# A change to a kernel

A Trainium2 kernel in raw Bass. Each change is traced through the code before it is run; then its result is given, and at the end why.

## The inputs

From the reference program:

~~~python
kernel_name = 'mk_recurrent_d2_jaxref_r8_93f330'
~~~

The reference program's inputs, by name, type and shape:

~~~text
L0_attn_x: float32 [32, 256, 128]
L0_attn_ln1_g: float32 [2, 128]
L0_attn_ln1_b: float32 [2, 128]
L0_attn_ln2_g: float32 [2, 128]
L0_attn_ln2_b: float32 [2, 128]
L0_attn_wq: float32 [2, 128, 128]
L0_attn_bq: float32 [2, 128]
L0_attn_wk: float32 [2, 128, 128]
L0_attn_bk: float32 [2, 128]
L0_attn_wv: float32 [2, 128, 128]
L0_attn_bv: float32 [2, 128]
L0_attn_wo: float32 [2, 128, 128]
L0_attn_w1: float32 [2, 128, 512]
L0_attn_b1: float32 [2, 512]
L0_attn_w2: float32 [2, 512, 128]
L0_ffn_router_w: float32 [64, 128]
L0_ffn_w_gate: float32 [64, 128, 96]
L0_ffn_w_up: float32 [64, 128, 96]
L0_ffn_w_down: float32 [64, 96, 128]
L0_ffn_ws_gate_up: float32 [128, 192]
L0_ffn_ws_down: float32 [96, 128]
L1_attn_Wq: float32 [128, 128]
L1_attn_bq: float32 [128]
L1_attn_Wk: float32 [2, 128, 128]
L1_attn_bk: float32 [2, 128]
L1_attn_Wv: float32 [2, 128, 128]
L1_attn_bv: float32 [2, 128]
L1_attn_Wo: float32 [128, 128]
L1_attn_bo: float32 [128]
L1_attn_ln_g: float32 [128]
L1_attn_ln_b: float32 [128]
L1_ffn_gate_w: float32 [128, 32]
L1_ffn_shared_gate_w: float32 [128, 256]
L1_ffn_shared_up_w: float32 [128, 256]
L1_ffn_shared_down_w: float32 [256, 128]
L1_ffn_routed_gate_w: float32 [32, 128, 256]
L1_ffn_routed_up_w: float32 [32, 128, 256]
L1_ffn_routed_down_w: float32 [32, 256, 128]
~~~

## The kernel

This version passes the check below. Parts that the changes do not touch are left out, as marked.

~~~python
from contextlib import ExitStack
import concourse.bass as bass
from concourse import mybir
F32 = mybir.dt.float32
BF16 = mybir.dt.bfloat16
I32 = mybir.dt.int32
U32 = mybir.dt.uint32
ALU = mybir.AluOpType
ACT = mybir.ActivationFunctionType
X_AXIS = mybir.AxisListType.X
P = 128
C = 128
B = 32
S = 256
TOK = B * S
NT = TOK // P
# ... lines 17 to 24 left out
E1, F1 = 32, 256
# ... lines 26 to 29 left out
SORTED_TILES = NT + E1
IN_FLIGHT = 4
PER_LOAD = 2
# ... lines 33 to 37 left out
C_ID, C_BLK, C_TRI, C_IOTA, C_TOKV, C_ONE, C_P = 0, 128, 256, 384, 416, 480, 608
C_TILE = 609
NCST = C_TILE + SORTED_TILES
def mixed_layers(nc, x, w0, cols, rows, rot, cst, ws, wsd, we0, wd0, w1, we1, out):
# ... lines 42 to 46 left out
    srt = nc.dram_tensor("srt", (SORTED_TILES * P, C), F32, kind="Internal").ap()
    ysd = nc.dram_tensor("ysd", (SORTED_TILES * P, C), F32, kind="Internal").ap()
# ... lines 49 to 51 left out
    srt_t, ys_t, out_t = tiled(srt), tiled(ysd), tiled(out)
    ctx = ExitStack()
    with ctx:
        def sb(name, shape, dt=F32):
            return ctx.enter_context(nc.sbuf_tensor(name, shape, dt))
        def sem(name):
            return ctx.enter_context(nc.semaphore(name))
        def sems(stage, names):
            return {n: sem(f"{stage}_{n}") for n in names}
        ps = ctx.enter_context(nc.psum_tensor("ps", [P, 8, 512], F32))
# ... lines 62 to 67 left out
        WE1 = big[:, :].rearrange("p (e f) -> p e f", e=E1)
# ... lines 69 to 90 left out
        CST = sb("CST", [P, NCST])
# ... lines 92 to 103 left out
        qk = sb("qk", [P, 2, 2, S])
# ... lines 105 to 107 left out
        att = sb("att", [P, 2, TPU, C])
# ... lines 109 to 118 left out
        ident = CST[:, C_ID:C_ID + P]
# ... lines 120 to 123 left out
        ld_small, ld_w, ld_late, zeroed = sem("ld_small"), sem("ld_w"), sem("ld_late"), sem("zeroed")
        in_sem = [sem(f"s1_xin{g}") for g in range(2)]
        zero = early([P, C])
        with nc.Block() as block:
            @block.sync
            def _(sp):
# ... lines 130 to 136 left out
            def _(act):
# ... lines 138 to 141 left out
            def _(pool):
# ... lines 143 to 147 left out
            def _(dve):
# ... lines 149 to 157 left out
        layer_sems = sems("layer", LAYER)
        norm_sems = sems("norm", ["stats0", "rstd0", "xn", "xnTp", "xnT"])
        norm_bufs = (st, mv, ve, rs)
        def rstd_step(pool, s, u, g, ready, done, bufs=norm_bufs):
            _, mv, ve, rs = bufs
# ... lines 163 to 166 left out
        def stats_step(dve, g, src, done, bufs=norm_bufs):
            st, mv, _, _ = bufs
# ... lines 169 to 174 left out
        def norm_step(dve, g, src, dst, done, bufs=norm_bufs):
            _, mv, _, rs = bufs
# ... lines 177 to 187 left out
        def layer_tensor(pe, s, i, l, after_att, after_wo, after_norm2, after_hidden, after_y, score_free, first,
# ... lines 189 to 230 left out
            for g in range(2):
                u = 2 * n0 + g
                pe.wait_ge(s["att"], u + 1)
# ... lines 234 to 259 left out
            for g in range(2):
                u = 2 * n0 + g
                pe.wait_ge(s["hT"], u + 1)
# ... lines 263 to 277 left out
        def layer_scalar(act, s, i, l, before_norm2):
# ... lines 279 to 295 left out
            for g in range(2):
# ... lines 297 to 301 left out
                last.then_inc(s["hT"], 1)
# ... lines 303 to 310 left out
        def layer_vector(dve, s, i, l, unit_src, before_hidden, ahead, after_y, after_probs=None):
# ... lines 312 to 335 left out
            for g in range(2):
                dve.wait_ge(s["pv"], 2 * n0 + g + 1)
                dve.tensor_tensor(att[:, g, :, :].rearrange("p t (h d) -> p (t h) d", h=HEADS),
                                  bank(g, Q)[:, 0:S].rearrange("p (a d) -> p a d", d=DH),
                                  rsm[:, g, :, :].rearrange("p t h -> p (t h)").unsqueeze(2)
                                  .to_broadcast([P, TPU * HEADS, DH]), ALU.mult).then_inc(s["att"], 1)
# ... lines 342 to 371 left out
        def stage1():
            s = dict(layer_sems)
            s.update(norm_sems)
            s.update(sems("s1", ["logits", "lg", "lmax", "lexp", "wrow", "key",
                                    "keyTp", "keyT", "gu", "sg", "hs", "down", "ff"]))
            xn_out = [sem(f"s1_xn_out{g}") for g in range(2)]
            w_out = [sem(f"s1_w_out{g}") for g in range(2)]
            ff_out = [sem(f"s1_ff_out{g}") for g in range(2)]
            with nc.Block() as block:
                @block.sync
                def _(sp):
                    sp.dma_start(srt_t, zero[:, :].unsqueeze(1).to_broadcast([P, SORTED_TILES, C])).then_inc(zeroed, 16)
                    def turn(i, last):
                        for g in range(2):
                            u = 2 * i + g
                            sp.wait_ge(s["xn"], u + 1)
                            if not last:
                                sp.dma_start(xin[:, g, :, :], x_t[:, tiles(i + 1, g), :]).then_inc(in_sem[g], 16)
                            sp.dma_start(xw_t[:, tiles(i, g), 0:C], z0[:, g, :, :]).then_inc(xn_out[g], 16)
                        for g in range(2):
                            u = 2 * i + g
                            sp.wait_ge(s["wrow"], u + 1)
                            sp.dma_start(xw_t[:, tiles(i, g), C:XW], wr[:, g, :, :]).then_inc(w_out[g], 16)
                        for g in range(2):
                            u = 2 * i + g
                            sp.wait_ge(s["ff"], u + 1)
                            sp.dma_start(ffn0_t[:, tiles(i, g), :], ff[:, g, :, :]).then_inc(ff_out[g], 16)
# ... lines 399 to 408 left out
                def _(pool):
                    def ahead(i):
# ... lines 411 to 413 left out
                    def turn(i, last):
                        for g in range(2):
                            rstd_step(pool, s, 2 * i + g, g, "stats2", "rstd2")
                        if not last:
                            ahead(i + 1)
# ... lines 419 to 423 left out
                def _(pe):
                    def turn_rows(i, first=False):
                        if not first:
                            pe.wait_ge(s["keyT"], i)
                        for g in range(2):
                            pe.wait_ge(s["xn"], 2 * i + g + 1)
                            transpose_unit(pe, g, T, 0, z0, s["xnTp"])
                    def ahead(i):
# ... lines 432 to 439 left out
                    def turn(i, first, final):
# ... lines 441 to 447 left out
                        def shared(g):
# ... lines 449 to 452 left out
                            last.then_inc(s["gu"], 1)
                        def shared_down():
                            for g in range(2):
# ... lines 456 to 459 left out
                                last.then_inc(s["down"], 1)
                            key_transposes()
                        layer_tensor(pe, s, i, 0, after_att=shared, after_wo=lambda: None,
# ... lines 463 to 466 left out
                                     first=first)
# ... lines 468 to 474 left out
                def _(act):
                    def ahead(i):
                        for g in range(2):
                            act.wait_ge(s["xnTp"], 2 * i + g + 1)
                            act.activation(xnT[:, g, :], bank(g, T)[:, 0:S], ACT.Copy).then_inc(s["xnT"], 1)
                        front_scalar(act, s, i, 0)
                    def turn(i, final):
                        def silu():
                            act.wait_ge(s["lmax"], i + 1)
                            for g in range(2):
                                for t in range(TPU):
                                    last = act.activation(ex[:, g, t, :], lg[:, g, t, :], ACT.Exp,
                                                          bias=nl[:, g, t:t + 1])
                            last.then_inc(s["lexp"], 1)
                            for g in range(2):
                                act.wait_ge(s["gu"], 2 * i + g + 1)
                                act.activation(hs[:, g, :], bank(g, S0)[0:F0, 0:S], ACT.Silu).then_inc(s["sg"], 1)
                        layer_scalar(act, s, i, 0, before_norm2=silu)
                        if not final:
                            ahead(i + 1)
# ... lines 495 to 499 left out
                def _(dve):
# ... lines 501 to 517 left out
                    def turn(i, final):
# ... lines 519 to 552 left out
                        def ahead():
                            if not final:
                                stats(i + 1)
                            for g in range(2):
                                dve.wait_ge(s["down"], 2 * i + g + 1)
# ... lines 558 to 560 left out
                            dve.tensor_copy(keys[:, bass.ds(S * i, S)], bank(1, T)[:, S:2 * S]).then_inc(s["keyT"], 1)
# ... lines 562 to 582 left out
        def pick():
            lst = early([P, CAP])
            both = early([E0, 2 * CAP])
# ... lines 586 to 589 left out
            halves, moved, firsts, turned = sem("p_halves"), sem("p_moved"), sem("p_firsts"), sem("p_turned")
            with nc.Block() as block:
                @block.gpsimd
                def _(pool):
# ... lines 594 to 597 left out
                def _(sp):
                    sp.wait_ge(halves, 1)
                    sp.dma_start(both[:, CAP:2 * CAP], lst[E0:P, :]).then_inc(moved, 16)
                    sp.wait_ge(moved, 16)
                @block.tensor
                def _(pe):
                    pe.wait_ge(firsts, 1)
                    pe.transpose(bank(0, T)[0:CAP, 0:E0], fin[:, :], ident[0:E0, 0:E0]).then_inc(turned, 1)
                @block.vector
                def _(dve):
# ... lines 608 to 616 left out
                    dve.tensor_copy(both[:, 0:CAP], lst[0:E0, :]).then_inc(halves, 1)
# ... lines 618 to 621 left out
                    dve.wait_ge(turned, 1)
# ... lines 623 to 641 left out
        def stage2():
            s = dict(layer_sems)
            s.update(sems("s2", ["xeTp", "xeT", "eg", "es", "eh", "ehTp", "ehT", "ey", "ye", "idx"]))
            we_in = sem("s2_we_in")
            rows_in = [sem(f"s2_rows_in{j}") for j in range(EPT)]
            added = sem("s2_added")
            with nc.Block() as block:
                @block.sync
                def _(sp):
# ... lines 651 to 661 left out
                def _(pool):
# ... lines 663 to 666 left out
                    def ahead(i):
# ... lines 668 to 676 left out
                    def turn(i, first, final):
                        pool.wait_ge(s["idx"], i + 1)
                        carry_wait(EPT - 1)
                        for j in range(EPT):
                            if not first:
                                scatter(i - 1, j)
                            pool.indirect_dma_start(out=xe[:, j, :], out_offset=None, in_=xw[:, :],
                                                    in_offset=bass.IndirectOffsetOnAxis(ap=gi[:, j:j + 1], axis=0),
                                                    bounds_check=TOK - 1).then_inc(rows_in[j], 16)
                            if not first:
                                scattered(i - 1, j)
                                if j < EPT - 1:
                                    carry_wait(j)
                        for g in range(2):
                            rstd_step(pool, s, B + 2 * i + g, g, "stats2", "rstd2")
                        if not final:
                            ahead(i + 1)
# ... lines 694 to 703 left out
                def _(pe):
                    def turn(i, first, final):
                        def experts(part, units=(0, 1)):
                            for g in units:
                                u = 2 * i + g
                                for j in range(EG):
                                    n = EG * g + j
                                    if part == 0:
                                        pe.wait_ge(rows_in[n], 16 * (i + 1))
                                        last = pe.matmul(bank(g, S0)[:, j * CAP:(j + 1) * CAP], xe[:, n, 0:C],
                                                         ident[0:CAP, 0:CAP], start=True, stop=True)
                                    if part == 1:
                                        if j == 0:
                                            pe.wait_ge(s["xeT"], u + 1)
                                            pe.wait_ge(we_in, 32 * (i + 1))
                                        last = pe.matmul(bank(g, S1)[0:CAP, j * S:j * S + 2 * F0], xeT[:, n, :],
                                                         wg[:, n, :], start=True, stop=True)
                                    if part == 2:
                                        last = pe.matmul(bank(g, T)[0:F0, j * CAP:(j + 1) * CAP], he[:, n, :],
                                                         ident[0:CAP, 0:CAP], start=True, stop=True)
                                    if part == 3:
                                        last = pe.matmul(bank(g, S0)[0:CAP, j * C:(j + 1) * C], heT[:, n, :],
                                                         wdn[:, n, :], start=True, stop=True)
                                last.then_inc(s[("xeTp", "eg", "ehTp", "ey")[part]], 1)
                        def after_y():
                            for g in range(2):
                                pe.wait_ge(s["ehT"], 2 * i + g + 1)
                            if not final:
                                front_tensor(pe, s, i + 1, 1)
                            experts(3)
                        layer_tensor(pe, s, i, 1, after_att=lambda g: experts(0, (g,)), after_wo=lambda: experts(1),
                                     after_norm2=lambda: None, after_hidden=lambda: experts(2), after_y=after_y,
                                     hidden_free=s["eh"], first=False,
                                     score_free=lambda g: None if first else pe.wait_ge(s["ye"], 2 * i + g - 1))
# ... lines 738 to 743 left out
                def _(act):
                    def turn(i, final):
                        def rows():
                            for g in range(2):
                                act.wait_ge(s["xeTp"], 2 * i + g + 1)
                                act.activation(xeT[:, EG * g:EG * (g + 1), :].rearrange("p j c -> p (j c)"),
                                               bank(g, S0)[:, 0:EG * CAP], ACT.Copy).then_inc(s["xeT"], 1)
                        def silu():
                            for g in range(2):
                                act.wait_ge(s["eg"], 2 * i + g + 1)
                                act.activation(he[:, EG * g:EG * (g + 1), :],
                                               bank(g, S1)[0:CAP, :].rearrange("p (j f) -> p j f", j=EG)[:, :, 0:F0],
                                               ACT.Silu).then_inc(s["es"], 1)
                        layer_scalar(act, s, i, 1, before_norm2=lambda: (rows(), silu()))
                        if not final:
                            front_scalar(act, s, i + 1, 1)
# ... lines 760 to 764 left out
                def _(dve):
                    def from_x(i, g, t):
                        return X[:, TPU * i + HT * g + t, :]
                    def turn(i, final):
                        def hidden():
                            for g in range(2):
                                e = slice(EG * g, EG * (g + 1))
                                dve.wait_ge(s["es"], 2 * i + g + 1)
                                dve.tensor_tensor(he[:, e, :],
                                                  bank(g, S1)[0:CAP, :].rearrange("p (j f) -> p j f", j=EG)
                                                  [:, :, F0:2 * F0], he[:, e, :], ALU.mult).then_inc(s["eh"], 1)
# ... lines 776 to 779 left out
                        def weighted():
# ... lines 781 to 789 left out
                            dve.tensor_copy(si[:, :], sidx[:, bass.ds(EPT * i, EPT)]).then_inc(s["idx"], 1)
                        layer_vector(dve, s, i, 1, lambda i, g: X[:, tiles(i, g), :], before_hidden=hidden, after_y=weighted,
                                     ahead=lambda: None if final else front_vector(dve, s, i + 1, 1, from_x))
# ... lines 793 to 801 left out
        TE = sb("TE", [1, SORTED_TILES], I32)
        cum = sb("cum", [P, 2, E1], BF16)
        def stage3():
            s = dict(norm_sems)
            s.update(sems("s3", ["gsil", "x1", "proj", "biased", "silu", "sq", "n2",
# ... lines 807 to 841 left out
            in_x = [sem(f"s3_in_x{g}") for g in range(2)]
            in_g = [sem(f"s3_in_g{g}") for g in range(2)]
            o_x1 = [sem(f"s3_o_x1{g}") for g in range(2)]
            o_xs = [sem(f"s3_o_xs{g}") for g in range(2)]
            o_sh = [sem(f"s3_o_sh{g}") for g in range(2)]
            we1_in = sem("s3_we1")
            ls, lb = (COL[:, DEPTH * NCOL + n:DEPTH * NCOL + n + 1] for n in range(2))
            with nc.Block() as block:
                @block.sync
                def _(sp):
                    def load(i, g):
                        sp.dma_start(xin3[:, g, :, :], x_t[:, tiles(i, g), :]).then_inc(in_x[g], 16)
                        sp.dma_start(gin[:, g, :, :], ffn0_t[:, tiles(i, g), :]).then_inc(in_g[g], 16)
                    n_w = E1 * 768 // HALF
                    def turn(i, last):
                        for g in range(2):
                            sp.wait_ge(s["x1"], 2 * i + g + 1)
                            if not last:
                                load(i + 1, g)
                            sp.dma_start(x1_t[:, tiles(i, g), :], x1b[:, g, :, :]).then_inc(o_x1[g], 16)
                        sp.dma_start(big[:, bass.ds(n_w * i, n_w)], we1[:, bass.ds(n_w * i, n_w)]).then_inc(we1_in, 16)
                        for g in range(2):
                            sp.wait_ge(s["xs"], 2 * i + g + 1)
                            sp.dma_start(xs_t[:, tiles(i, g), :], xsb[:, g, :, :]).then_inc(o_xs[g], 16)
                        for g in range(2):
                            sp.wait_ge(s["sh"], 2 * i + g + 1)
                            sp.dma_start(sh_t[:, tiles(i, g), :], shb[:, g, :, :]).then_inc(o_sh[g], 16)
# ... lines 869 to 879 left out
                def _(pool):
# ... lines 881 to 883 left out
                    def ahead(i):
# ... lines 885 to 892 left out
                    def turn(i, final):
                        for g in range(2):
                            u = 2 * i + g
                            pool.wait_ge(s["oh"], u + 1)
                            pool.tensor_tensor(ct[:, g, :], oh[:, g, 0, :], oh[:, g, 1, :], ALU.add)
                            pool.drain()
                            if g == 1:
                                pool.wait_ge(s["rank"], 2 * i + 1)
                            pool.tensor_tensor(cum[:, 1 - g, :], cum[:, g, :], ct[:, g, :], ALU.add)\
                                .then_inc(s["cum"], 1)
                        if not final:
                            ahead(i + 1)
                        for g in range(2):
                            rstd_step(pool, s, 2 * i + g, g, "stats2", "rstd2")
# ... lines 907 to 911 left out
                def _(pe):
                    def ahead(i):
# ... lines 914 to 916 left out
                    def turn(i, first, final):
                        for g in range(2):
                            for t in range(TPU):
                                xt = xnT3[:, g, t * P:(t + 1) * P]
# ... lines 921 to 925 left out
                                last = pe.matmul(bank(g, T)[:, S + t * E1:S + (t + 1) * E1], xt,
                                                 W1[:, W_GATE:W_GATE + E1], start=True, stop=True)
                            last.then_inc(s["proj"], 1)
                        for g in range(2):
# ... lines 930 to 935 left out
                            last.then_inc(s["gu"], 1)
                            pe.wait_ge(s["oh"], u + 1)
                            pe.wait_ge(s["cum"], u + 1)
                            for t in range(TPU):
                                r = bank(g, T)[:, RANKS + t * E1:RANKS + (t + 1) * E1]
# ... lines 941 to 945 left out
                        for g in range(2):
# ... lines 947 to 954 left out
                            for t in range(TPU):
                                last = pe.transpose(bank(g, T)[:, t * P:(t + 1) * P], qkp[g][:, t, 0:C], ident)
                            last.then_inc(s["qTp"], 1)
                        for g in range(2):
# ... lines 959 to 965 left out
                            last.then_inc(s["down"], 1)
# ... lines 967 to 973 left out
                        if not final:
                            ahead(i + 1)
# ... lines 976 to 986 left out
                    ahead(0)
# ... lines 988 to 990 left out
                    with pe.Fori(1, HALF - 1) as i:
# ... lines 992 to 994 left out
                def _(act):
# ... lines 996 to 1000 left out
                    def rows(i):
                        for g in range(2):
                            act.wait_ge(s["xnTp"], B + 2 * i + g + 1)
                            act.activation(xnT3[:, g, :], bank(g, T)[:, 0:S], ACT.Copy).then_inc(s["xnT"], 1)
                    def turn(i, final):
                        for g in range(2):
                            act.wait_ge(s["biased"], 2 * i + g + 1)
                            act.activation(qkp[g][:, :, :], qkp[g][:, :, :], ACT.Silu).then_inc(s["silu"], 1)
# ... lines 1009 to 1015 left out
                        for g in range(2):
                            act.wait_ge(s["gu"], 2 * i + g + 1)
                            act.activation(hid[g], bank(g, S0), ACT.Silu).then_inc(s["sgate"], 1)
                        if not final:
# ... lines 1020 to 1022 left out
                        for g in range(2):
                            act.wait_ge(s["qTp"], 2 * i + g + 1)
                            act.activation(qT[:, g, :], bank(g, T)[:, 0:S], ACT.Copy).then_inc(s["qT"], 1)
# ... lines 1026 to 1031 left out
                        for g in range(2):
                            act.wait_ge(s["down"], 2 * i + g + 1)
                            act.activation(shb[:, g, :, :].rearrange("p t c -> p (t c)"), bank(g, S0)[:, 0:S], ACT.Copy)\
                               .then_inc(s["sh"], 1)
                        if not final:
                            rows(i + 1)
# ... lines 1038 to 1044 left out
                    rows(0)
                    with act.Fori(0, HALF - 1) as i:
# ... lines 1047 to 1049 left out
                def _(dve):
# ... lines 1051 to 1058 left out
                    def turn(i, final):
                        for g in range(2):
# ... lines 1061 to 1072 left out
                            dve.tensor_copy(lg1[:, g, :, :].rearrange("p t e -> p (t e)"),
                                            bank(g, T)[:, S:S + TPU * E1]).then_inc(s["lg"], 1)
# ... lines 1075 to 1084 left out
                            for t in range(TPU):
                                last = dve.tensor_scalar(oh[:, g, t, :], CST[:, C_IOTA:C_IOTA + E1], ei[:, g, t:t + 1],
# ... lines 1087 to 1093 left out
                        for g in range(2):
                            dve.wait_ge(s["rank"], 2 * i + g + 1)
                            for t in range(TPU):
                                dve.scalar_tensor_tensor(junk[:, g, t, :], bank(g, T)[:, RANKS + t * E1:RANKS + (t + 1) * E1],
                                                                1.0, oh[:, g, t, :], ALU.mult, ALU.mult,
# ... lines 1099 to 1103 left out
                        for g in range(2):
# ... lines 1105 to 1107 left out
                            dve.scalar_tensor_tensor(f, f, 0.5, rn[:, g, :].unsqueeze(2).to_broadcast([P, NG, LD]),
                                                     ALU.add, ALU.mult).then_inc(s["kn"], 1)
                        for g in range(2):
                            dve.wait_ge(s["sgate"], 2 * i + g + 1)
                            dve.tensor_tensor(hid[g], bank(g, S1), hid[g], ALU.mult).then_inc(s["hmul"], 1)
                        for g in range(2):
                            dve.wait_ge(s["states"], 2 * i + g + 1)
                            dve.tensor_tensor(st0[g], bank(g, Q)[:, 0:C], CST[:, C_BLK:C_BLK + C], ALU.mult)
                            dve.drain()
                            dve.tensor_tensor(stt_[g], bank(g, Q)[:, C:2 * C], st0[g], ALU.mult).then_inc(s["state"], 1)
                        for g in range(2):
                            dve.tensor_copy(RNK[:, tiles(i, g)], rk[:, g, :])
                        for g in range(2):
                            dve.wait_ge(s["tanh"], 2 * i + g + 1)
                            dve.tensor_scalar(sc[:, g, :], th[:, g, :], 0.5, 0.5, ALU.mult, ALU.add).then_inc(s["sc"], 1)
                        if not final:
# ... lines 1124 to 1127 left out
                        if not final:
# ... lines 1129 to 1141 left out
                    with dve.Fori(0, HALF - 1) as i:
# ... lines 1143 to 1145 left out
        def place():
            placed = [sem(f"pl_placed{b}") for b in range(2)]
            loaded = [sem(f"pl_loaded{b}") for b in range(2)]
            counted, slots, started = sem("pl_counted"), sem("pl_slots"), sem("pl_started")
            cnt = late([P, E1])
            ci = sb("ci", [P, E1], I32)
            nt = late([P, E1])
            end = late([P, E1])
            off = late([P, E1])
            eq = pr[:, :, :, :, :].rearrange("p g a b c -> p (g a b c)")[:, 0:NT * E1].rearrange("p (t e) -> p t e", e=E1)
# ... lines 1156 to 1161 left out
            pairs = NT // (2 * n_b)
            with nc.Block() as block:
                @block.tensor
                def _(pe):
                    pe.matmul(bank(0, T)[:, 0:E1], ONES[:, :], cum[:, 0, :], start=True, stop=True).then_inc(counted, 1)
                @block.vector
                def _(dve):
                    dve.memset(zb[:, :], 0.0)
                    dve.wait_ge(counted, 1)
                    dve.tensor_scalar(ci[:, :], bank(0, T)[:, 0:E1], float(P - 1), None, ALU.add)
# ... lines 1172 to 1176 left out
                    dve.tensor_tensor_scan(end[:, :], nt[:, :], CST[:, C_ONE:C_ONE + E1], 0.0, ALU.add, ALU.mult)
# ... lines 1178 to 1180 left out
                    dve.tensor_scalar(off[:, :], off[:, :], float(P), None, ALU.mult)
                    dve.tensor_tensor(eq, EID[:, :].unsqueeze(2).to_broadcast([P, NT, E1]),
                                      CST[:, C_IOTA:C_IOTA + E1].unsqueeze(1).to_broadcast([P, NT, E1]), ALU.is_equal)
                    dve.drain()
                    dve.tensor_tensor(eq, eq, off[:, :].unsqueeze(1).to_broadcast([P, NT, E1]), ALU.mult)
                    dve.drain()
                    dve.tensor_reduce(sl[:, :], eq, X_AXIS, ALU.add)
                    dve.drain()
                    dve.tensor_tensor(SLOT[:, :], sl[:, :], RNK[:, :], ALU.add)
                    dve.drain()
                    for b in range(2):
                        dve.tensor_copy(ix[b][:, :], SLOT[:, n_b * b:n_b * (b + 1)]).then_inc(slots, 1)
                    te = pT[0:1, :, :, :, :].rearrange("p g a b c -> p (g a b c)")
                    for h in range(3):
                        n = SORTED_TILES // 3
                        part = te[:, 0:n * E1].rearrange("p (t e) -> p t e", e=E1)
                        t0 = C_TILE + h * n
                        dve.tensor_tensor(part, end[0:1, :].unsqueeze(1).to_broadcast([1, n, E1]),
                                          CST[0:1, t0:t0 + n].unsqueeze(2).to_broadcast([1, n, E1]), ALU.is_le)
                        dve.drain()
                        dve.tensor_reduce(tef[:, h * n:(h + 1) * n], part, X_AXIS, ALU.add)
                        dve.drain()
                    dve.tensor_scalar(TE[:, :], tef[:, :], float(E1 - 1), None, ALU.min)
                    with dve.Fori(1, pairs) as j:
                        for b in range(2):
                            dve.wait_ge(started, 2 * j + b - 1)
                            dve.wait_ge(placed[b], 16 * n_b * j)
                            dve.tensor_tensor(ix[b][:, :], SLOT[:, bass.ds(n_b * (2 * j + b), n_b)], zb[:, :], ALU.add)\
                               .then_inc(slots, 1)
                @block.sync
                def _(sp):
                    def load(j, b):
                        sp.dma_start(xb[b], xs_t[:, bass.ds(n_b * (2 * j + b), n_b), :]).then_inc(loaded[b], 16)
                    for b in range(2):
                        load(0, b)
                    with sp.Fori(0, pairs - 1) as j:
                        for b in range(2):
                            sp.wait_ge(placed[b], 16 * n_b * (j + 1))
                            load(j + 1, b)
                    for b in range(2):
                        sp.wait_ge(placed[b], 16 * n_b * pairs)
                @block.gpsimd
                def _(pool):
                    def scatter(j, b):
                        pool.wait_ge(loaded[b], 16 * (j + 1))
                        pool.wait_ge(slots, 2 * j + b + 1)
                        pool.tensor_tensor(carrier1[:, b:b + 1], carrier1[:, 2:3], carrier1[:, 3:4], ALU.add).then_inc(started, 1)
                        for k in range(n_b):
                            pool.indirect_dma_start(out=srt[:, :],
                                                    out_offset=bass.IndirectOffsetOnAxis(ap=ix[b][:, k:k + 1], axis=0),
                                                    in_=xb[b][:, k, :], in_offset=None,
                                                    bounds_check=SORTED_TILES * P - 1).then_inc(placed[b], 16)
                    pool.memset(carrier1[:, :], 0)
                    pool.drain()
                    with pool.Fori(0, pairs) as j:
                        for b in range(2):
                            scatter(j, b)
        tef = late([1, SORTED_TILES])
# ... lines 1239 to 1346 stand in the diff
            s = sems("s5", ["sum", "silu", "res", "idx", "started"])
            got, ld, stored = ([sem(f"s5_{n}{k}") for k in range(2)] for n in ("got", "ld", "stored"))
            def four(buf):
                return buf[:, :, :, :].rearrange("p g a b -> p (g a) b")
            def half_of(buf, k):
                return buf[:, k, :, :, :].rearrange("p a b c -> p (a b c)")[:, 0:n_t * C]\
                    .rearrange("p (a c) -> p a c", c=C)
            yg = [four(v), four(z)]
            a1 = [half_of(pr, k) for k in range(2)]
            a2 = [half_of(pT, k) for k in range(2)]
            ob = [qk[:, k, :, :].rearrange("p n (b c) -> p (n b) c", c=C) for k in range(2)]
            pairs = NT // (2 * n_t)
            with nc.Block() as block:
                @block.sync
                def _(sp):
                    def load(j, k):
                        at = bass.ds(n_t * (2 * j + k), n_t)
                        sp.dma_start(a1[k], x1_t[:, at, :]).then_inc(ld[k], 16)
                        sp.dma_start(a2[k], sh_t[:, at, :]).then_inc(ld[k], 16)
                    def pair(j, last):
                        for k in range(2):
                            sp.wait_ge(s["res"], 2 * j + k + 1)
                            if not last:
                                load(j + 1, k)
                            sp.dma_start(out_t[:, bass.ds(n_t * (2 * j + k), n_t), :], ob[k]).then_inc(stored[k], 16)
                    for k in range(2):
                        load(0, k)
                    with sp.Fori(0, pairs - 1) as j:
                        pair(j, False)
                    pair(pairs - 1, True)
                    for k in range(2):
                        sp.wait_ge(stored[k], 16 * pairs)
                @block.gpsimd
                def _(pool):
                    pool.memset(carrier5[:, :], 0)
                    pool.drain()
                    with pool.Fori(0, pairs) as j:
                        for k in range(2):
                            pool.wait_ge(s["idx"], 2 * j + k + 1)
                            pool.tensor_tensor(carrier5[:, k:k + 1], carrier5[:, 2:3], carrier5[:, 3:4], ALU.add)\
                                .then_inc(s["started"], 1)
                            for n in range(n_t):
                                pool.indirect_dma_start(out=yg[k][:, n, :], out_offset=None, in_=ysd[:, :],
                                                        in_offset=bass.IndirectOffsetOnAxis(ap=iv[k][:, n:n + 1], axis=0),
                                                        bounds_check=SORTED_TILES * P - 1).then_inc(got[k], 16)
                @block.scalar
                def _(act):
                    with act.Fori(0, pairs) as j:
                        for k in range(2):
                            act.wait_ge(s["sum"], 2 * j + k + 1)
                            act.activation(a2[k], a2[k], ACT.Silu).then_inc(s["silu"], 1)
                @block.vector
                def _(dve):
                    def pair(j, first, final):
                        for k in range(2):
                            dve.wait_ge(s["started"], 2 * j + k + 1)
                            dve.wait_ge(got[k], 16 * n_t * (j + 1))
                            dve.wait_ge(ld[k], 32 * (j + 1))
                            dve.tensor_tensor(a2[k], a2[k], yg[k], ALU.add).then_inc(s["sum"], 1)
                            if not final:
                                dve.drain()
                                dve.tensor_copy(iv[k][:, :], SLOT[:, bass.ds(n_t * (2 * j + 2 + k), n_t)])\
                                   .then_inc(s["idx"], 1)
                            dve.wait_ge(s["silu"], 2 * j + k + 1)
                            dve.tensor_tensor(a2[k], a2[k], X[:, bass.ds(n_t * (2 * j + k), n_t), :], ALU.mult)
                            dve.drain()
                            if not first:
                                dve.wait_ge(stored[k], 16 * j)
                            dve.tensor_tensor(ob[k], a2[k], a1[k], ALU.add).then_inc(s["res"], 1)
                    for k in range(2):
                        dve.tensor_copy(iv[k][:, :], SLOT[:, n_t * k:n_t * (k + 1)]).then_inc(s["idx"], 1)
                    pair(0, True, False)
                    with dve.Fori(1, pairs - 1) as j:
                        pair(j, False, False)
                    pair(pairs - 1, False, True)
# ... lines 1422 to 1424 left out
def pack(inputs):
# ... lines 1426 to 1443 left out
    d["rows"] = np.broadcast_to(r[None, :], (P, r.size))
# ... lines 1445 to 1459 left out
    k[:, C_IOTA:C_IOTA + E1] = np.arange(E1)
# ... lines 1461 to 1463 left out
    k[:, C_TILE:] = np.arange(SORTED_TILES)
# ... lines 1465 to 1473 left out
    e = np.concatenate([a["L1_ffn_routed_gate_w"], a["L1_ffn_routed_up_w"],
                        a["L1_ffn_routed_down_w"].reshape(E1, 2, P, C).transpose(0, 2, 1, 3).reshape(E1, P, 2 * C)],
                       axis=2)
    d["we1"] = e.transpose(1, 0, 2).reshape(P, E1 * 768)
    return {n: np.ascontiguousarray(v) for n, v in d.items()}
_ARGS = ["x", "w0", "cols", "rows", "rot", "cst", "ws", "wsd", "we0", "wd0", "w1", "we1"]
# ... lines 1480 to 1491 left out
~~~

## The check

Each version is built for the chip and then run in the instruction-level simulator with its race detector on. The run must end, and the outputs must be finite and agree with the reference within bounds. A version can fail by a data race, a semaphore race, a deadlock, NaN or inf, wrong values, a read of memory that it has not written, or a refusal by the build. The simulator fills memory that was never written with NaN and refuses most reads of bytes that still belong to an earlier tile. The race detector takes semaphore waits and drains, with what follows from them, as order. Queue order serves between TensorE's matmuls and transposes, except in the row-tile case below; on another engine it does not order a compute instruction's write after an earlier compute instruction's read, whatever the distance. It also counts as data races, when nothing orders them, two engines on one PSUM bank and 32-partition quadrant, reads included; two matmuls from different row tiles of one tiling mode into one bank and quadrant; and two Pool instructions in which different Q7 cores both read or both write the same 16 partitions, the cores being counted from each operand's start partition. A wait on an engine's compute instruction covers its earlier compute instructions. Most reads of SBUF or PSUM bytes last written under another tensor's name are refused, padding included.

## Change 1, to the kernel above

~~~diff
--- before.py
+++ after.py
@@ -1239,108 +1239,154 @@
         place()
         def stage4():
             n_t = IN_FLIGHT
-            s = sems("s4", ["row_in", "xTp", "xT", "gu", "silu", "h", "hTp", "hT", "yp", "y", "row_out"])
+            chunks = SORTED_TILES // n_t
+            s = sems("s4", ["xTp", "xT", "gu", "silu", "h", "hTp", "hT", "yp", "y"])
+            row_in, row_out = ([sem(f"s4_{n}{b}") for b in range(2)] for n in ("row_in", "row_out"))
             def four(buf):
                 return buf[:, :, :, :].rearrange("p g a b -> p (g a) b")
-            xt, yb = four(v), four(att)
+            xt = [four(v), four(z)]
+            yb = [qk[:, k, :, :].rearrange("p n (b c) -> p (n b) c", c=C) for k in range(2)]
             xT = [zT[:, k // 2, k % 2 * P:(k % 2 + 1) * P] for k in range(n_t)]
             hb = [pr[:, k // 2, k % 2, :, :].rearrange("p a b -> p (a b)")[:, 0:F1] for k in range(n_t)]
             hT = [pT[:, k // 2, k % 2, :, :].rearrange("p a b -> p (a b)")[:, 0:F1] for k in range(n_t)]
             def gu(k):
-                return ps[:, 2 * k, :]
-            def misc(k):
-                return ps[:, 2 * k + 1, :]
-            turns = SORTED_TILES // n_t
+                return ps[:, k % 2, :]
+            def xTp(k):
+                return ps[:, 2 + k % 2, 0:P]
+            def hTp(k):
+                return ps[:, 4 + k % 2, 0:F1]
+            def yp(k):
+                return ps[:, 6 + k % 2, 0:C]
             with nc.Block() as block:
                 @block.sync
                 def _(sp):
-                    def load(i):
-                        sp.dma_start(xt, srt_t[:, bass.ds(n_t * i, n_t), :]).then_inc(s["row_in"], 16)
-                    def turn(i, ahead):
-                        if ahead:
-                            sp.wait_ge(s["xTp"], n_t * (i + 2))
-                            load(i + 2)
-                        sp.wait_ge(s["y"], n_t * (i + 1))
-                        sp.dma_start(ys_t[:, bass.ds(n_t * i, n_t), :], yb).then_inc(s["row_out"], 16)
-                    load(0)
-                    sp.wait_ge(s["xTp"], n_t)
-                    load(1)
-                    with sp.Fori(0, turns - 2) as i:
-                        turn(i, True)
-                    turn(turns - 2, False)
-                    turn(turns - 1, False)
-                    sp.wait_ge(s["row_out"], 16 * turns)
+                    def load(j, b):
+                        sp.dma_start(xt[b], srt_t[:, bass.ds(n_t * j, n_t), :]).then_inc(row_in[b], 16)
+                    def store(j, b):
+                        sp.wait_ge(s["y"], n_t * j + n_t)
+                        sp.dma_start(ys_t[:, bass.ds(n_t * j, n_t), :], yb[b]).then_inc(row_out[b], 16)
+                    def both(q, ahead):
+                        for b in range(2):
+                            if ahead:
+                                sp.wait_ge(s["xTp"], n_t * (2 * q + b) + n_t)
+                                load(2 * q + b + 2, b)
+                            store(2 * q + b, b)
+                    for b in range(2):
+                        load(b, b)
+                    with sp.Fori(0, chunks // 2 - 1) as q:
+                        both(q, True)
+                    both(chunks // 2 - 1, False)
+                    for b in range(2):
+                        sp.wait_ge(row_out[b], 8 * chunks)
                 @block.tensor
                 def _(pe):
-                    def turn_rows(i):
-                        pe.wait_ge(s["row_in"], 16 * (i + 1))
+                    def up(t, k, e, first):
+                        pe.wait_ge(s["xT"], t + 1)
+                        if not first:
+                            pe.wait_ge(s["h"], t - 1)
+                        pe.matmul(gu(k), xT[k % n_t], WE1[:, e, 0:2 * F1], start=True, stop=True).then_inc(s["gu"], 1)
+                    def row_transpose(k, b, pairs):
+                        if k % n_t == 0:
+                            pe.wait_ge(row_in[b], 16 * pairs)
+                        pe.transpose(xTp(k), xt[b][:, k % n_t, :], ident).then_inc(s["xTp"], 1)
+                    def hidden_transpose(t, k):
+                        pe.wait_ge(s["h"], t + 1)
+                        for f in range(2):
+                            last = pe.transpose(hTp(k)[:, f * P:(f + 1) * P],
+                                                hb[k % n_t][:, f * P:(f + 1) * P], ident)
+                        last.then_inc(s["hTp"], 1)
+                    def down(t, k, e, first):
+                        pe.wait_ge(s["hT"], t + 1)
+                        if not first:
+                            pe.wait_ge(s["y"], t - 1)
+                        for f in range(2):
+                            last = pe.matmul(yp(k), hT[k % n_t][:, f * P:(f + 1) * P],
+                                             WE1[:, e, 2 * F1 + f * C:2 * F1 + (f + 1) * C],
+                                             start=(f == 0), stop=(f == 1))
+                        last.then_inc(s["yp"], 1)
+                    def experts(at, n):
+                        return nc.values_load_multi_w_load_instructions(
+                            TE[0:1, bass.ds(at, n)], engines=[mybir.EngineType.PE], min_val=0, max_val=E1 - 1,
+                            skip_runtime_bounds_check_because="place() stores a count of experts, clamped to E1 - 1")[1]
+                    def chunk(q, b, e, first=False, final=False):
                         for k in range(n_t):
-                            pe.transpose(misc(k)[:, 0:P], xt[:, k, :], ident).then_inc(s["xTp"], 1)
-                    def turn(i, e, first, final):
-                        for k in range(n_t):
-                            if not first:
-                                pe.wait_ge(s["y"], n_t * (i - 1) + k + 1)
-                            pe.matmul(gu(k), xT[k], WE1[:, e[k], 0:2 * F1], start=True, stop=True).then_inc(s["gu"], 1)
-                        if not final:
-                            turn_rows(i + 1)
-                            pe.wait_ge(s["xT"], n_t * (i + 2))
-                        for k in range(n_t):
-                            pe.wait_ge(s["h"], n_t * i + k + 1)
-                            for f in range(2):
-                                last = pe.transpose(misc(k)[:, (f + 1) * P:(f + 2) * P], hb[k][:, f * P:(f + 1) * P],
-                                                    ident)
-                            last.then_inc(s["hTp"], 1)
-                        for k in range(n_t):
-                            pe.wait_ge(s["hT"], n_t * i + k + 1)
-                            for f in range(2):
-                                last = pe.matmul(gu(k)[:, 0:C], hT[k][:, f * P:(f + 1) * P],
-                                                 WE1[:, e[k], 2 * F1 + f * C:2 * F1 + (f + 1) * C],
-                                                 start=(f == 0), stop=(f == 1))
-                            last.then_inc(s["yp"], 1)
-                    def group(j, first=False, final=False):
-                        _, e = nc.values_load_multi_w_load_instructions(
-                            TE[0:1, bass.ds(n_t * PER_LOAD * j, n_t * PER_LOAD)], engines=[mybir.EngineType.PE],
-                            min_val=0, max_val=E1 - 1)
-                        for n in range(PER_LOAD):
-                            turn(PER_LOAD * j + n, e[n_t * n:n_t * (n + 1)], first and n == 0,
-                                 final and n == PER_LOAD - 1)
-                    turn_rows(0)
-                    pe.wait_ge(s["xT"], n_t)
-                    group(0, first=True)
-                    with pe.Fori(1, turns // PER_LOAD - 1) as j:
-                        group(j)
-                    group(turns // PER_LOAD - 1, final=True)
+                            t = n_t * (2 * q + b) + k
+                            up(t, k, e[k + 3], first and k < 2)
+                            if not (final and k >= 2):
+                                row_transpose(k + 2, b if k < 2 else 1 - b, q + 1 + b)
+                            if not (first and k < 2):
+                                hidden_transpose(t - 2, k + 2)
+                            if not (first and k < 3):
+                                down(t - 3, k + 1, e[k], isinstance(t, int) and t < 5)
+                    def pair(q, first=False, final=False):
+                        for b in range(2):
+                            f, l = first and b == 0, final and b == 1
+                            if f:
+                                e = [None] * 3 + list(experts(0, n_t))
+                            else:
+                                e = experts(n_t * (2 * q + b) - 3, n_t + 3)
+                            chunk(q, b, e, f, l)
+                    for t in range(2):
+                        row_transpose(t, 0, 1)
+                    pair(0, first=True)
+                    with pe.Fori(1, chunks // 2 - 1) as q:
+                        pair(q)
+                    pair(chunks // 2 - 1, final=True)
+                    t, e = SORTED_TILES, experts(SORTED_TILES - 3, 3)
+                    for k in range(2):
+                        hidden_transpose(t - 2 + k, 2 + k)
+                        down(t - 3 + k, 1 + k, e[k], False)
+                    down(t - 1, 3, e[2], False)
                 @block.scalar
                 def _(act):
-                    def rows(i):
+                    def rows(t, k):
+                        act.wait_ge(s["xTp"], t + 1)
+                        act.activation(xT[k % n_t], xTp(k), ACT.Copy).then_inc(s["xT"], 1)
+                    def result(t, k, b, pairs=None):
+                        if k % n_t == 0 and pairs is not None:
+                            act.wait_ge(row_out[b], 16 * pairs)
+                        act.wait_ge(s["yp"], t + 1)
+                        act.activation(yb[b][:, k % n_t, :], yp(k), ACT.Copy).then_inc(s["y"], 1)
+                    def chunk(q, b, first=False, final=False):
                         for k in range(n_t):
-                            act.wait_ge(s["xTp"], n_t * i + k + 1)
-                            act.activation(xT[k], misc(k)[:, 0:P], ACT.Copy).then_inc(s["xT"], 1)
-                    def turn(i, first, final):
-                        for k in range(n_t):
-                            act.wait_ge(s["gu"], n_t * i + k + 1)
+                            t = n_t * (2 * q + b) + k
+                            act.wait_ge(s["gu"], t + 1)
                             act.activation(hb[k], gu(k)[:, 0:F1], ACT.Silu).then_inc(s["silu"], 1)
-                        if not final:
-                            rows(i + 1)
-                        if not first:
-                            act.wait_ge(s["row_out"], 16 * i)
-                        for k in range(n_t):
-                            act.wait_ge(s["yp"], n_t * i + k + 1)
-                            act.activation(yb[:, k, :], gu(k)[:, 0:C], ACT.Copy).then_inc(s["y"], 1)
-                    rows(0)
-                    turn(0, True, False)
-                    with act.Fori(1, turns - 1) as i:
-                        turn(i, False, False)
-                    turn(turns - 1, False, True)
+                            if not (final and k >= 2):
+                                rows(t + 2, k + 2)
+                            if not (first and k < 3):
+                                result(t - 3, k + 1, b if k == 3 else 1 - b,
+                                       None if isinstance(q, int) and q == 0 else q)
+                    def pair(q, first=False, final=False):
+                        for b in range(2):
+                            chunk(q, b, first and b == 0, final and b == 1)
+                    for t in range(2):
+                        rows(t, t)
+                    pair(0, first=True)
+                    with act.Fori(1, chunks // 2 - 1) as q:
+                        pair(q)
+                    pair(chunks // 2 - 1, final=True)
+                    for k in range(3):
+                        result(SORTED_TILES - 3 + k, 1 + k, 1)
                 @block.vector
                 def _(dve):
-                    with dve.Fori(0, turns) as i:
+                    def product(t, k):
+                        dve.wait_ge(s["silu"], t + 1)
+                        dve.tensor_tensor(hb[k], gu(k)[:, F1:2 * F1], hb[k], ALU.mult).then_inc(s["h"], 1)
+                    def turned(t, k):
+                        dve.wait_ge(s["hTp"], t + 1)
+                        dve.tensor_copy(hT[k % n_t], hTp(k)).then_inc(s["hT"], 1)
+                    def chunk(j, first=False):
                         for k in range(n_t):
-                            dve.wait_ge(s["silu"], n_t * i + k + 1)
-                            dve.tensor_tensor(hb[k], gu(k)[:, F1:2 * F1], hb[k], ALU.mult).then_inc(s["h"], 1)
-                        for k in range(n_t):
-                            dve.wait_ge(s["hTp"], n_t * i + k + 1)
-                            dve.tensor_copy(hT[k], misc(k)[:, P:3 * P]).then_inc(s["hT"], 1)
+                            t = n_t * j + k
+                            product(t, k)
+                            if not (first and k < 2):
+                                turned(t - 2, k + 2)
+                    chunk(0, True)
+                    with dve.Fori(1, chunks) as j:
+                        chunk(j)
+                    for k in range(2):
+                        turned(SORTED_TILES - 2 + k, 2 + k)
         stage4()
         def stage5():
             n_t = IN_FLIGHT
~~~

### Trace

1. The hunks, in order.
 - Setup: `chunks` = 96 // 4 = 24. Semaphores `row_in` and `row_out` become two each, one per buffer.
 - Buffers: `xt` is now `four(v)` and `four(z)`; `yb` is the two halves of `qk` instead of `att`. `xT`, `hb`, `hT` keep `zT`, `pr`, `pT`.
 - PSUM: `gu` takes banks 0-1, `xTp` 2-3, `hTp` 4-5, `yp` 6-7, by tile parity.
 - SP: loads run two chunks ahead and stores go out per buffer.
 - PE: a pipeline per tile does up(t), row transpose(t+2), hidden transpose(t-2), down(t-3). Expert indices come in loads of 4, 7 or 3.
 - ACT: silu(t), rows(t+2), result(t-3). DVE: product(t), turned(t-2). Each has an epilogue.

2. Shapes and legality. `qk` is [P, 2, 2, 256] F32, so `yb[b]` is [P, 4, 128], the shape of a chunk of `ys_t`; stage5's `ob` uses the same view. `four(v)` and `four(z)` are stage5's `yg`, indexed `[:, n, :]` with 4 tiles. `gu` is 512 fp32, one bank; `hTp` is [P, 256], matching `hT[k]`. All PSUM access is by PE, ACT and DVE, and the DMAs touch only SBUF and DRAM. DVE's product has one PSUM input. No SBUF tensor is added.

3. Who writes the new buffers first? `xt[b]` is written whole by `load` before a transpose reads it, and `yb[b]` is written tile by tile by `result` before `store` reads it. Stale bytes under `v`, `z` and `qk` are therefore never read here. What `place()`'s `xb` aliases is left out, but SP there waits `placed[b]` at 16 * n_b * pairs, so its scatters out of `xb` are finished before its block ends.

4. Row loads. `load(j + 2, b)` follows `sp.wait_ge(s["xTp"], n_t * (2 * q + b) + n_t)`: for q=0, b=0 xTp >= 4, so tiles 0-3 have been read from `xt[0]`.
 PE waits for tile 0 with 16 * 1. At q=0, b=0, k=2, `row_transpose(4, 1, 1)` handles tile 4 in buffer 1 and waits 16. At b=1, k=2, buffer 0 and `q + 1 + b` = 2 give 32, and chunk 2 is the second load into buffer 0. At q=5 the same places want 96 and 112: chunk 11 is buffer 1's sixth load, and chunk 12 is buffer 0's seventh. The last chunk skips k >= 2.
 Could two loads share a semaphore in flight? The next load needs xTp counts that PE gives only after waiting for the previous load's full 16, so no.

5. `xTp` banks. Does transpose(t+2) overwrite a bank before ACT has read tile t? `up(t)` comes first on PE and waits xT >= t+1, which is the copy of tile t. Tile t+1 sits in the other bank. For `xT`, rows(t+4) runs on ACT after gu >= t+3, which covers up(t)'s read of the slot.

6. `gu` banks. up(t) waits `pe.wait_ge(s["h"], t - 1)`, the product of tile t-2, which itself waited for silu(t-2). Both readers of the bank are done. Tile 2 waits h >= 1; tiles 0 and 1 skip it. ACT and DVE read one bank in sequence through `silu`.

7. `hb` slot. silu(t) writes the slot of tile t-4. It waits gu >= t+1, and PE issued hidden_transpose(t-4) at step t-2, before up(t). A wait on PE's instruction covers earlier ones, and that transpose had waited for h of t-4, so the DVE accesses are ordered too.

8. `hTp` banks. hidden_transpose(t-2) reuses the bank of t-4 with no wait of its own for DVE's copy. Is that copy finished? In step t-1, PE ran down(t-4), which waits hT >= t-3, the copy of t-4. First trips: step 2 writes tile 0, step 3 tile 1 then down(0); step 4 writes tile 2 after hT >= 1. At the end hidden(94) follows down(92), and hidden(95) follows down(93). The order holds through that earlier wait.
 For the `hT` slots, turned(t+4) waits for a transpose issued after down(t).

9. `yp` banks. down of tile u waits `y >= u - 1`, the result of tile u-2. The exemption `isinstance(t, int) and t < 5` covers u = 0 and 1 only; at t=5, u=2 waits y >= 1. In a Fori t is not an int, and in the last pair t >= 88. The pair of matmuls has start then stop in its own bank, with no other group open in it.

10. `yb` reuse. At k=3, ACT begins tile 0 of chunk 2q+b and waits `row_out[b]` at 16 * q: earlier stores on that buffer number q. For q=0 it is skipped. At k=0..2 it writes tiles 1-3 of the previous chunk into buffer 1-b, with no wait needed. SP's store waits y >= 4j+4. At the end 8 * 24 = 192 = 16 * 12 per buffer.

11. Expert indices. The load starts at t0 - 3, so `e[k + 3]` is tile t0+k and `e[k]` is tile t0+k-3. In the first chunk `[None] * 3` shifts four values; down(0) at k=3 uses e[3], tile 0. For q=0, b=1 the slice is 1..7; for q=11, b=1 it is 89..95. The epilogue loads 93..95 and uses e[0], e[1], e[2] for 93, 94, 95, with parities 1, 2, 3. `place()` clamps TE with `float(E1 - 1), None, ALU.min`, so the skipped runtime check hides no bad index.

12. Deadlock. y of tile 4j+3 comes at step 4j+6, where PE first needs transpose 4j+8, in chunk j+2. SP issued `load(2 * q + b + 2, b)` before `store(j)`, so PE is not blocked. Chunk j+3 is needed only at step 4j+10, after the store can go. ACT's result(t-3) needs hT of t-3, made by DVE at step t-1 from a transpose at PE's step t-1. DVE's turned(t-2) needs PE's step t, whose up(t) and transpose(t+2) need only ACT's and DVE's earlier steps. ACT's rows(t+2) needs a transpose before hidden(t-2). No cycle appears, and total counts end at 96 on every tile semaphore.

13. Build questions. PE register loads grow from three loads of 8 to one of 4, five of 7 and one of 3, with a new keyword argument `skip_runtime_bounds_check_because`. How the builder frees registers and whether it takes that argument is not printed; the Trainium skill does not say. Two more semaphores are held, out of the 256 on the core, of which some are reserved.

14. Weighing. No fault was found in the orders, counts or indices. The riskiest new access is hidden_transpose's reuse of an `hTp` bank without its own wait, closed by `pe.wait_ge(s["hT"], t + 1)` in the preceding down. The remaining doubt is a build refusal over registers. The forecast is that the version passes.

Verdict before the run: it passes the check (chance of passing: 80 in 100).

### Result

The version passed the check. It also gave the right result on a Trainium2 chip.

## Why change 1 passed

A near version failed with a semaphore race:

~~~text
SemaphoreRace: PE (I-3715) waits for semaphore $229 s4_row_in >= 16, which can be met by SP (I-3654) (incremented it to 16) and also by SP (I-3655) (incremented it to 32): on hardware the wait may pass after either.
~~~

From that version to this one (the hunks that bear on the fault; 4 others are left out):

~~~diff
--- before.py
+++ after.py
@@ -1241,5 +1241,6 @@
             n_t = IN_FLIGHT
             chunks = SORTED_TILES // n_t
-            s = sems("s4", ["row_in", "xTp", "xT", "gu", "silu", "h", "hTp", "hT", "yp", "y", "row_out"])
+            s = sems("s4", ["xTp", "xT", "gu", "silu", "h", "hTp", "hT", "yp", "y"])
+            row_in, row_out = ([sem(f"s4_{n}{b}") for b in range(2)] for n in ("row_in", "row_out"))
             def four(buf):
                 return buf[:, :, :, :].rearrange("p g a b -> p (g a) b")
@@ -1250,15 +1251,19 @@
             hT = [pT[:, k // 2, k % 2, :, :].rearrange("p a b -> p (a b)")[:, 0:F1] for k in range(n_t)]
             def gu(k):
-                return ps[:, 2 * (k % n_t), :]
-            def misc(k):
-                return ps[:, 2 * (k % n_t) + 1, :]
+                return ps[:, k % 2, :]
+            def xTp(k):
+                return ps[:, 2 + k % 2, 0:P]
+            def hTp(k):
+                return ps[:, 4 + k % 2, 0:F1]
+            def yp(k):
+                return ps[:, 6 + k % 2, 0:C]
             with nc.Block() as block:
                 @block.sync
                 def _(sp):
                     def load(j, b):
-                        sp.dma_start(xt[b], srt_t[:, bass.ds(n_t * j, n_t), :]).then_inc(s["row_in"], 16)
+                        sp.dma_start(xt[b], srt_t[:, bass.ds(n_t * j, n_t), :]).then_inc(row_in[b], 16)
                     def store(j, b):
                         sp.wait_ge(s["y"], n_t * j + n_t)
-                        sp.dma_start(ys_t[:, bass.ds(n_t * j, n_t), :], yb[b]).then_inc(s["row_out"], 16)
+                        sp.dma_start(ys_t[:, bass.ds(n_t * j, n_t), :], yb[b]).then_inc(row_out[b], 16)
                     def both(q, ahead):
                         for b in range(2):
@@ -1272,18 +1277,21 @@
                         both(q, True)
                     both(chunks // 2 - 1, False)
-                    sp.wait_ge(s["row_out"], 16 * chunks)
+                    for b in range(2):
+                        sp.wait_ge(row_out[b], 8 * chunks)
                 @block.tensor
                 def _(pe):
-                    def up(t, k, e):
+                    def up(t, k, e, first):
                         pe.wait_ge(s["xT"], t + 1)
+                        if not first:
+                            pe.wait_ge(s["h"], t - 1)
                         pe.matmul(gu(k), xT[k % n_t], WE1[:, e, 0:2 * F1], start=True, stop=True).then_inc(s["gu"], 1)
-                    def row_transpose(t, k, b):
+                    def row_transpose(k, b, pairs):
                         if k % n_t == 0:
-                            pe.wait_ge(s["row_in"], 16 * ((t + n_t) // n_t) if isinstance(t, int) else 4 * t + 16)
-                        pe.transpose(misc(k)[:, 0:P], xt[b][:, k % n_t, :], ident).then_inc(s["xTp"], 1)
+                            pe.wait_ge(row_in[b], 16 * pairs)
+                        pe.transpose(xTp(k), xt[b][:, k % n_t, :], ident).then_inc(s["xTp"], 1)
                     def hidden_transpose(t, k):
                         pe.wait_ge(s["h"], t + 1)
                         for f in range(2):
-                            last = pe.transpose(misc(k)[:, (f + 1) * P:(f + 2) * P],
+                            last = pe.transpose(hTp(k)[:, f * P:(f + 1) * P],
                                                 hb[k % n_t][:, f * P:(f + 1) * P], ident)
                         last.then_inc(s["hTp"], 1)
@@ -1301,14 +1309,14 @@
                             TE[0:1, bass.ds(at, n)], engines=[mybir.EngineType.PE], min_val=0, max_val=E1 - 1,
                             skip_runtime_bounds_check_because="place() stores a count of experts, clamped to E1 - 1")[1]
-                    def chunk(j, b, e, first=False, final=False):
+                    def chunk(q, b, e, first=False, final=False):
                         for k in range(n_t):
-                            t = n_t * j + k
-                            up(t, k, e[k + 3])
+                            t = n_t * (2 * q + b) + k
+                            up(t, k, e[k + 3], first and k < 2)
                             if not (final and k >= 2):
-                                row_transpose(t + 2, k + 2, b if k < 2 else 1 - b)
+                                row_transpose(k + 2, b if k < 2 else 1 - b, q + 1 + b)
                             if not (first and k < 2):
                                 hidden_transpose(t - 2, k + 2)
                             if not (first and k < 3):
-                                down(t - 3, k + 1, e[k], isinstance(t, int) and t < n_t + 3)
+                                down(t - 3, k + 1, e[k], isinstance(t, int) and t < 5)
                     def pair(q, first=False, final=False):
                         for b in range(2):
@@ -1318,7 +1326,7 @@
                             else:
                                 e = experts(n_t * (2 * q + b) - 3, n_t + 3)
-                            chunk(2 * q + b, b, e, f, l)
+                            chunk(q, b, e, f, l)
                     for t in range(2):
-                        row_transpose(t, t, 0)
+                        row_transpose(t, 0, 1)
                     pair(0, first=True)
                     with pe.Fori(1, chunks // 2 - 1) as q:
~~~

The weak place is the start of SP: `for b in range(2): load(b, b)` issues two loads with nothing between them. Each buffer has its own semaphore, `.then_inc(row_in[b], 16)`, and PE waits `pe.wait_ge(row_in[b], 16 * pairs)`. A value of 16 on `row_in[0]` can then come from chunk 0's load alone. Chunk 2's load follows `xTp` >= 4, and PE reaches that only after its own wait on `row_in[0]`.

The near version gave both loads `s["row_in"]`, and the first wait was `16 * ((t + n_t) // n_t)` = 16 at t = 0. The message has PE (I-3715) waiting for 16, which SP (I-3654) or SP (I-3655) can meet. Those are likely the two opening loads, chunk 0 and chunk 1.

The deciding rule is in the message, and the Trainium skill's DMA page states it too: a load's 16 increments come from engines that finish independently, so two DMAs in flight on one semaphore can satisfy a wait before the first has landed. It asks for one semaphore per in-flight slot. The kernel before change 1 also had one `row_in`, but `sp.wait_ge(s["xTp"], n_t)` stood between `load(0)` and `load(1)`.

The trace in hindsight. The forecast was right. Step 4 decided it: it asked whether two loads could share a semaphore in flight and closed that with PE's wait. Its counts 16, 32, 96 and 112 hold on recount.

Step 12 is false in "need only ACT's and DVE's earlier steps": `row_transpose` also waits `row_in[b]`, which SP's loads raise. The order survives, since the step's first half places that load ahead of `store(j)`.

Step 14 named the `hTp` reuse as the riskiest access; the near run broke at the row loads instead.

Step 3 noted that what `xb` aliases is left out; it rested on the printed wait on `placed[b]`, which holds. Step 13 left open the register use and the keyword argument; the result settles both, since the version was built.

To carry over. When a change lets two DMA loads be in flight together, check that each in-flight buffer that is waited for on its own has its own semaphore, and that a buffer's next load is issued only after a wait on its previous one.
